# A change to a kernel

A Trainium2 kernel in Tile. Each change is traced through the code before it is run; then its result is given, and at the end why.

## The kernel

This version passes the check below.

~~~python
from collections import deque
from contextlib import ExitStack
import concourse.bass as bass
import concourse.tile as tile
from concourse import mybir
from concourse.masks import make_identity, make_upper_triangular
from concourse._compat import with_exitstack
F32 = mybir.dt.float32
BF16 = mybir.dt.bfloat16
I32 = mybir.dt.int32
AF = mybir.ActivationFunctionType
ALU = mybir.AluOpType
AX = mybir.AxisListType
PSUM = bass.MemoryType.PSUM
P = 128
TS = 16
SC = 4
NS = 2
NH = 4
@with_exitstack
def kernel_body(
    ctx: ExitStack,
    tc: tile.TileContext,
    x: bass.AP,
    h0: bass.AP,
    w_ih: bass.AP,
    w_hh: bass.AP,
    b_ih: bass.AP,
    b_hh: bass.AP,
    w_gate: bass.AP,
    w_gate_up: bass.AP,
    w_down: bass.AP,
    w_sh_gate_up: bass.AP,
    w_sh_down: bass.AP,
    out: bass.AP,
):
    nc = tc.nc
    B, T, D = x.shape
    G3 = w_ih.shape[1]
    E = w_gate.shape[1]
    IM = w_down.shape[1]
    ISH = w_sh_down.shape[0]
    NQ = D // P
    NB = T // TS
    NSH = ISH // IM
    NF = IM // P
    assert B * TS == P and D == 512 and G3 == 3 * D and IM == 256 and ISH % IM == 0
    NTOK = B * T
    NT = (2 * NTOK - E) // P + E
    NM = NTOK // P
    NW = NQ + NF
    assert NT <= P and E * NW == 2 * 2 * 3 * NQ
    const = ctx.enter_context(tc.tile_pool(name="const", bufs=1))
    wts = ctx.enter_context(tc.tile_pool(name="wts", bufs=1))
    xpool = ctx.enter_context(tc.tile_pool(name="xpool", bufs=3))
    state = ctx.enter_context(tc.tile_pool(name="state", bufs=1))
    two = ctx.enter_context(tc.tile_pool(name="two", bufs=2))
    three = ctx.enter_context(tc.tile_pool(name="three", bufs=3))
    dram = ctx.enter_context(tc.tile_pool(name="dram", bufs=1, space=bass.MemoryType.DRAM))
    ps_gru = ctx.enter_context(tc.tile_pool(name="ps_gru", bufs=1, space=PSUM))
    ps_mm = ctx.enter_context(tc.tile_pool(name="ps_mm", bufs=3, space=PSUM))
    ps_o = ctx.enter_context(tc.tile_pool(name="ps_o", bufs=2, space=PSUM))
    ctx.enter_context(tc.manual_schedule())
    x_tiles = {}
    NG = 4
    turns = [(j, c, slice(32 * j + TS * c, 32 * j + TS * (c + 1))) for j in range(4) for c in range(2)]
    def load_x(k):
        xt = xpool.tile([P, NG, P], F32, tag="x", name=f"x_{k}")
        v = x.rearrange("(g c) t (j m) -> j c t g m", c=2, j=4)
        for j, c, ps in turns:
            nc.sync.dma_start(xt[ps], v[j, c, k * TS : (k + 1) * TS])
        x_tiles[k] = xt
    def load_x_plain(k):
        xt = xpool.tile([P, D], F32, tag="x", name=f"x_{k}")
        nc.sync.dma_start(xt, x[:, k * TS : (k + 1) * TS, :])
        x_tiles[k] = xt
    def by_state(w):
        v = w.rearrange("(j q i) n -> j i q n", j=4, i=32)
        return [(slice(32 * j, 32 * j + 32), v[j]) for j in range(4)]
    we = wts.tile([P, E, NW, D], F32, name="we")
    wih = we[:, E - 2 : E].rearrange("p e w n -> p (e w n)").rearrange("p (q n) -> p q n", q=NQ)
    whh = we[:, E - 4 : E - 2].rearrange("p e w n -> p (e w n)").rearrange("p (q n) -> p q n", q=NQ)
    bias = const.tile([P, G3], F32, name="bias")
    bias_h = we[:, 0, 0:2].rearrange("p w n -> p (w n)")
    load_x_plain(0)
    for q in range(NQ):
        if q == NQ - 1:
            nc.sync.dma_start(bias, b_ih.partition_broadcast(P))
            nc.sync.dma_start(bias_h, b_hh[0 : 2 * D].partition_broadcast(P))
        nc.sync.dma_start(wih[:, q], w_ih.rearrange("(p q) n -> q p n", q=NQ)[q])
    load_x_plain(1)
    w_hh_v = w_hh.rearrange("(q p) n -> p q n", p=P)
    for g in (0, 2, 1):
        cols = slice(g * D, (g + 1) * D)
        nc.sync.dma_start(whh[:, :, cols], w_hh_v[:, :, cols])
    load_x(2)
    h = state.tile([P, NQ, 32], F32, name="h")
    nc.vector.memset(h, 0.0)
    h0v = h0.rearrange("b (q j i) -> b j q i", q=NQ, j=4)
    for j in range(4):
        nc.scalar.dma_start(h[32 * j : 32 * j + B], h0v[:, j])
    nc.scalar.activation(const.tile([P, 1], F32, name="warm"), h[:, 0, B : B + 1], AF.Sigmoid)
    wg = wts.tile([P, NQ, 32], F32, name="wg")
    nc.vector.memset(wg, 0.0)
    wsu = [wts.tile([P, NQ, 2, IM], F32, name=f"wsu_{c}") for c in range(NSH)]
    wsd = [wts.tile([P, NF, D], F32, name=f"wsd_{c}") for c in range(NSH)]
    loads = deque()
    def load(*parts):
        def issue():
            for tile_, src in parts:
                nc.gpsimd.dma_start(tile_, src)
        loads.append(issue)
    def load_shared():
        load((wg[:, :, 0:E], w_gate.rearrange("(q p) e -> p q e", p=P)))
        up = w_sh_gate_up.rearrange("d (two c f) -> two c d f", two=2, f=IM)
        down = w_sh_down.rearrange("(c f p) n -> c p f n", p=P, f=NF)
        for c in range(NSH):
            for two_i in range(2):
                src = up[two_i, c].rearrange("(q p) f -> p q f", p=P)
                for qs in (slice(0, NQ // 2), slice(NQ // 2, NQ)):
                    load((wsu[c][:, qs, two_i, :], src[:, qs]))
            for f in range(NF):
                load((wsd[c][:, f, :], down[c][:, f, :]))
    def load_expert(e):
        for ps, src in by_state(w_gate_up[e]):
            load((we[ps, e, 0:NQ, :], src))
        for f in range(NF):
            load((we[:, e, NQ + f, :], w_down[e, f * P : (f + 1) * P, :]))
    seeds = [const.tile([P, SC, 2 * P], F32, name=f"seeds_{i}") for i in range(NS)]
    seeds_n = [const.tile([P, SC, P], F32, name=f"seeds_n_{i}") for i in range(NS)]
    seed_hn = we[:, 0, 2, 0:P]
    states = [const.tile([P, NQ, 32], F32, name=f"hT_{i}") for i in range(NH)]
    nc.vector.memset(seeds[0], 0.0)
    ident = const.tile([P, P], F32, name="ident")
    make_identity(nc, ident)
    banks = {g: ps_gru.tile([P, D], F32, name=f"ps_{g}") for g in ("rn", "z", "x")}
    for bank in banks.values():
        nc.tensor.matmul(
            bank[:, 0 : 2 * P], seeds[0][:, 0, 0:P], seeds[0][:, 0], start=True, stop=True
        )
    gate_of = {"r": banks["rn"][:, 0:P], "n": banks["rn"][:, P : 2 * P], "z": banks["z"][:, 0:P]}
    xT_of = {}
    def turn_x_plain(k):
        ps = ps_o.tile([P, NQ, P], F32, tag="po", name=f"xTp_{k}")
        xt = x_tiles.pop(k)
        for q in range(NQ):
            nc.tensor.transpose(ps[:, q, :], xt.rearrange("p (m q) -> p q m", q=NQ)[:, q], ident)
        xT_of[k] = two.tile([P, NG, NQ, 32], F32, tag="xrT", name=f"xT_{k}")
        nc.vector.tensor_copy(
            xT_of[k].rearrange("p g q s -> p q g s"), ps.rearrange("p q (g s) -> p q g s", g=NG)
        )
    turn_x_plain(0)
    for st in [seed_hn, *seeds[1:], *states]:
        nc.vector.memset(st, 0.0)
    tri = const.tile([P, P], BF16, name="tri")
    make_upper_triangular(nc, tri, val=1.0, diag=False)
    ones = const.tile([P, P], BF16, name="ones")
    nc.gpsimd.memset(ones, 1.0)
    before = const.tile([P, E, E], F32, name="before")
    upto = const.tile([P, E, E], F32, name="upto")
    nc.gpsimd.memset(before, 0.0)
    nc.gpsimd.memset(upto, 0.0)
    for e in range(E):
        if e:
            nc.gpsimd.memset(before[:, e, 0:e], 1.0)
        nc.gpsimd.memset(upto[:, e, 0 : e + 1], 1.0)
    def counting(name, n, base, step, channel):
        i = const.tile([P, n], I32, name=f"{name}_i")
        nc.gpsimd.iota(i, [[step, n]], base=base, channel_multiplier=channel)
        f = const.tile([P, n], F32, name=name)
        nc.vector.tensor_copy(f, i)
        return f
    part = counting("part", 1, 0, 0, 1)
    first_place = counting("first_place", E, 0, NTOK, 0)
    full = counting("full", NM, 0, P, 0)
    behind = counting("behind", 1, P - 1, 0, -1)
    ahead = counting("ahead", 1, 1 - P, 0, 1)
    row_of = counting("row_of", 1, 0, 0, 1)
    seq_i = const.tile([P, 1], I32, name="seq_i")
    nc.gpsimd.iota(seq_i, [[0, 1]], base=0, channel_multiplier=1)
    nc.vector.tensor_scalar(seq_i, seq_i, TS.bit_length() - 1, None, ALU.arith_shift_right)
    nc.vector.tensor_scalar(seq_i, seq_i, T - TS, None, ALU.mult)
    nc.vector.tensor_tensor(row_of, row_of, seq_i, ALU.add)
    said_0 = const.tile([P, E, 2], F32, name="said_0")
    said = [const.tile([P, 2, 2], F32, name=f"said_{i}") for i in range(1, 3)]
    sel = const.tile([P, E], F32, name="sel")
    nc.vector.tensor_reduce(
        sel, ident.rearrange("p (q x) -> p x q", q=4)[:, 0:E, :], AX.X, ALU.add
    )
    gi = const.tile([P, 4, 3, P], F32, name="gi")
    gi_dram = [
        [
            dram.tile([4, B, TS, P], F32, name=f"gid_n_{i}"),
            dram.tile([4, B, TS, 2 * P], F32, name=f"gid_rz_{i}"),
        ]
        for i in range(NB)
    ]
    b_hn = b_hh[2 * D : G3].rearrange("(q j i) -> j q i", q=NQ, j=4)
    for j in range(4):
        nc.gpsimd.dma_start(
            seed_hn[32 * j : 32 * j + B].rearrange("b (q i) -> b q i", q=NQ),
            b_hn[j].partition_broadcast(B),
        )
    for tile_ in seeds_n:
        nc.gpsimd.tensor_copy(tile_, seed_hn.unsqueeze(1).broadcast_to([P, SC, P]))
    rows = dram.tile([B, T, D], F32, name="rows")
    listed = dram.tile([E * NM + 1, P, 2], F32, name="listed")
    vacant = we[:, 1, 0].rearrange("p (l v) -> p l v", v=2)[:, 0:P]
    lanes = we[:, 1, 1, 0:P].bitcast(I32)
    nc.gpsimd.iota(lanes, [[T, B], [1, TS]], base=0, channel_multiplier=0)
    nc.vector.memset(vacant[:, :, 1], 0.0)
    nc.vector.tensor_copy(vacant[:, :, 0], lanes)
    load((listed[0 : E * NM], vacant), (listed[E * NM : E * NM + 1], vacant[0:1]))
    spare = deque()
    def for_transposes(shape, name):
        spare.rotate(-1)
        n = shape[0] * (shape[1] if len(shape) > 1 else 1)
        bank = spare[0][:, 0:n]
        return bank if len(shape) == 1 else bank.rearrange("p (a b) -> p a b", b=shape[1])
    turned_x = {}
    def transpose_x(k):
        xT = two.tile([P, NG, NQ, 32], F32, tag="xrT", name=f"xT_{k}")
        nc.vector.transpose(
            xT.rearrange("p g q s -> p (g q s)"), x_tiles.pop(k).rearrange("p g (i q) -> p g q i", q=NQ)
        )
        xT_of[k] = xT
        if k + 1 < NB:
            load_x(k + 1)
    def multiply(ps, lhs, rhs, start, stop):
        for c in range(4):
            nc.tensor.matmul(
                ps[32 * c : 32 * c + 32],
                lhs(c),
                rhs,
                start=start,
                stop=stop,
                skip_group_check=True,
            )
    def columns(t_):
        return lambda c: t_[:, 32 * c : 32 * c + 32]
    WINDOW = 1.1
    afterwards = deque()
    class Piece:
        def __init__(self, issue, end=None, parts=NQ, cost=1, size=P):
            self.issue, self.end, self.parts, self.cost, self.size = issue, end, parts, cost, size
            self.done = 0
        def left(self):
            return (self.parts - self.done) * self.cost
        def run(self, room):
            a, b = self.done, self.parts
            if room is not None:
                b = min(b, a + int(room / self.cost + 0.5))
            if b > a or self.parts == 0:
                self.issue(slice(a * self.size, b * self.size))
            self.done = b
            if b == self.parts and self.end is not None:
                self.end()
            return (b - a) * self.cost
    def matmul_piece(issue, end=None):
        return Piece(issue, end)
    def afterward(cost, work):
        item = [cost, work]
        afterwards.append(item)
        def needed():
            while item in afterwards:
                afterwards.popleft()[1]()
        return needed
    held = deque(maxlen=3)
    def bank_of(shape, name):
        if len(held) == 3:
            for needed in held[0]:
                needed()
        readers = []
        held.append(readers)
        return ps_mm.tile(shape, F32, tag="mm", name=name), readers
    def catch_up(room):
        while afterwards and (room is None or afterwards[0][0] <= room):
            cost, work = afterwards.popleft()
            work()
            if room is not None:
                room -= cost
    def project(k, g):
        box = {}
        def issue(q, cols):
            if q == 0 and cols.start == 0:
                if k in turned_x:
                    turned_x.pop(k)()
                box["ps"], _ = bank_of([P, D], f"gip_{k}_{g}")
            multiply(
                box["ps"][:, cols],
                lambda c: xT_of[k][:, c, q, :],
                wih[:, q, g * D + cols.start : g * D + cols.stop],
                start=(q == 0 and cols.start == 0),
                stop=(q == NQ - 1 and cols.stop == D),
            )
        def by_group(t_):
            return t_.rearrange("p (q j i) -> p j q i", q=NQ, j=4)
        def end():
            to_gi = gi[:, :, g, :].rearrange("p j (q i) -> p j q i", q=NQ)
            bias_g = by_group(bias[:, g * D : (g + 1) * D])
            if k == 0:
                nc.vector.tensor_tensor(to_gi, by_group(box["ps"]), bias_g, ALU.add)
            else:
                nc.scalar.copy(to_gi, by_group(box["ps"]))
                nc.gpsimd.tensor_tensor(to_gi, to_gi, bias_g, ALU.add)
            if g > 0:
                to = gi_dram[k][g % 2].rearrange("j b t n -> (b t) j n")
                projected.add((k, "rzn"[g]))
                by = nc.sync if k else nc.scalar
                if g == 1:
                    by.dma_start(to.rearrange("p j (a n) -> p j a n", a=2), gi[:, :, 0:2, :])
                else:
                    by.dma_start(to, gi[:, :, 2, :])
        return [
            matmul_piece(lambda cols, q=q: issue(q, cols), end if q == NQ - 1 else None)
            for q in range(NQ)
        ]
    projected = set()
    def load_seeds(c, of="nz"):
        k, o = divmod(c * SC, TS)
        steps = slice(o, o + SC)
        for g in of:
            assert (k, g) in projected
            tile_, at_row, src = (
                (seeds_n[c % NS], B, gi_dram[k][0]) if g == "n" else (seeds[c % NS], 0, gi_dram[k][1])
            )
            for j in range(4):
                by = nc.sync if c else nc.scalar
                row = 32 * j + at_row
                by.dma_start(tile_[row : row + B], src[j, :, steps, :])
    def open_gate(n, g):
        if n >= T:
            return
        c, t = divmod(n, SC)
        if g == "n":
            src = seeds_n[c % NS][:, t]
        else:
            src = seeds[c % NS][:, t].rearrange("p (a n) -> p a n", a=2)[:, "rz".index(g)]
        nc.scalar.copy(gate_of[g], src)
    whh_v = whh.rearrange("p q (a k j i) -> p q j a k i", a=3, k=NQ, j=4)
    hc_of = {}
    def hc_of_block(k):
        return hc_of[k // 2][:, NG * (k % 2) : NG * (k % 2) + NG]
    turned_gates = {g: state.tile([P, NQ, 32], F32, name=f"{g}T") for g in "rnz"}
    hn = state.tile([P, NQ, B], F32, name="hn")
    last_hn = state.tile([P, 1], F32, name="last_hn")
    def step(n):
        k, t = divmod(n, TS)
        c, ts = divmod(n, SC)
        hT, new = states[n % NH], states[(n + 1) % NH][:, :, 0:B]
        for g, gates in (("rn", slice(0, 3, 2)), ("z", slice(1, 2))):
            n_ = len(g)
            for q in range(NQ):
                for j in range(4):
                    nc.tensor.matmul(
                        banks[g][32 * j : 32 * j + B, 0 : n_ * P].rearrange(
                            "b (a k i) -> b a k i", a=n_, k=NQ
                        ),
                        hT[:, q, 0:B],
                        whh_v[:, q, j, gates],
                        start=False,
                        stop=(q == NQ - 1),
                        skip_group_check=True,
                    )
        def turned(g):
            gT = turned_gates[g]
            nc.vector.transpose(gT.rearrange("p a b -> p (a b)"), gate_of[g])
            return gT
        r, nT = turned("r")[:, :, 0:B], turned("n")
        nc.scalar.activation(r, r, AF.Sigmoid)
        open_gate(n + 1, "r")
        open_gate(n + 1, "n")
        nc.vector.tensor_tensor(r, nT[:, :, 0:B], r, ALU.mult)
        nc.vector.tensor_tensor(r, nT[:, :, B : 2 * B], r, ALU.add)
        nn = r
        nc.scalar.activation(nn, nn, AF.Tanh)
        z = turned("z")[:, :, 0:B]
        nc.scalar.activation(z, z, AF.Sigmoid)
        open_gate(n + 1, "z")
        nc.vector.tensor_tensor(hn, hT[:, :, 0:B], nn, ALU.subtract)
        nc.gpsimd.tensor_copy(last_hn, hn[:, 0, 0:1])
        nc.vector.tensor_tensor(z, z, hn, ALU.mult)
        nc.vector.tensor_tensor(new, nn, z, ALU.add)
        if t == 0 and k % 2 == 0:
            hc_of[k // 2] = two.tile([P, 2 * NG, NQ, 32], F32, tag="hc", name=f"hc_{k // 2}")
        nc.scalar.copy(
            hc_of_block(k).rearrange("p g q (c t) -> p q g c t", t=TS)[:, :, :, :, t],
            new.rearrange("p q (g c) -> p q g c", c=2),
        )
    lg_of, rank_of, any_of, places_of, chosen, weight_of = {}, {}, {}, {}, {}, {}
    count = const.tile([P, E], BF16, name="count")
    def choose(k):
        hc = hc_of_block(k)
        ps = bank_of([P, P + E], f"lgp_{k}")[0]
        for q in range(NQ):
            nc.tensor.matmul(
                ps[32 * q : 32 * q + 32, 0:P], wg[:, q, :], hc[:, :, q, :], start=True, stop=True
            )
        parts = two.tile([P, P], F32, tag="parts", name=f"parts_{k}", bufs=1)
        nc.scalar.copy(parts, ps[:, 0:P])
        lg_of[k] = ps, parts
    def sum_logits(k):
        ps, parts = lg_of[k]
        multiply(ps[:, P : P + E], columns(parts), sel, start=True, stop=True)
        lg = two.tile([P, E], F32, tag="lg", name=f"lg_{k}")
        nc.scalar.copy(lg, ps[:, P : P + E])
        lg_of[k] = lg
    def order_experts(k):
        lg = lg_of[k]
        of_j = lg.unsqueeze(1).broadcast_to([P, E, E])
        of_e = lg.unsqueeze(2).broadcast_to([P, E, E])
        gt = two.tile([P, E, E], F32, tag="gt", name=f"gt_{k}", bufs=1)
        eq = two.tile([P, E, E], F32, tag="eq", name=f"eq_{k}", bufs=1)
        nc.vector.tensor_tensor(gt, of_j, of_e, ALU.is_gt)
        nc.vector.tensor_tensor(eq, of_j, of_e, ALU.is_equal)
        nc.vector.tensor_tensor(eq, eq, before, ALU.mult)
        nc.vector.tensor_tensor(gt, gt, eq, ALU.add)
        rank = two.tile([P, E], F32, tag="rank", name=f"rank_{k}")
        nc.vector.tensor_reduce(rank, gt, AX.X, ALU.add)
        rank_of[k] = rank
    def weigh(k):
        lg, rank = lg_of.pop(k), rank_of.pop(k)
        ch = two.tile([P, 2, E], F32, tag="ch", name=f"ch_{k}")
        for i in range(2):
            nc.vector.tensor_scalar(ch[:, i, :], rank, float(i), None, ALU.is_equal)
        any_ = two.tile([P, E], BF16, tag="any", name=f"any_{k}")
        nc.vector.tensor_tensor(any_, ch[:, 0, :], ch[:, 1, :], ALU.add)
        any_of[k] = any_
        gap8 = two.tile([P, E], F32, tag="gap8", name=f"gap8_{k}")
        nc.vector.tensor_tensor(gap8, ch[:, 0, :], ch[:, 1, :], ALU.subtract)
        nc.vector.tensor_tensor(gap8, gap8, lg, ALU.mult)
        gap = two.tile([P, 1], F32, tag="gap", name=f"gap_{k}")
        nc.vector.tensor_reduce(gap, gap8, AX.X, ALU.add)
        w2 = two.tile([P, 2], F32, tag="w2", name=f"w2_{k}")
        nc.scalar.activation(w2[:, 0:1], gap, AF.Sigmoid)
        nc.scalar.activation(w2[:, 1:2], gap, AF.Sigmoid, scale=-1.0)
        chosen[k] = ch
        weight_of[k] = w2
    def weigh_all(k):
        ch, w2 = chosen.pop(k), weight_of.pop(k)
        comb = said_0[:, :, 1]
        nc.vector.tensor_scalar(comb, ch[:, 0, :], w2[:, 0:1], None, ALU.mult)
        nc.vector.scalar_tensor_tensor(comb, ch[:, 1, :], w2[:, 1:2], comb, ALU.mult, ALU.add)
        nc.vector.tensor_scalar(
            said_0[:, :, 0], row_of.broadcast_to([P, E]), 0.0, None, ALU.add
        )
    def count_places(k):
        any_ = any_of[k]
        ps = bank_of([P, E], f"posp_{k}")[0]
        multiply(ps, columns(tri), any_, start=True, stop=(k == 0))
        if k:
            multiply(ps, columns(ones), count, start=False, stop=True)
        places_of[k] = ps
    def give_places(k):
        any_, ps = any_of.pop(k), places_of.pop(k)
        place = two.tile([P, E], F32, tag="place", name=f"place_{k}")
        nc.vector.tensor_tensor(place, ps, first_place, ALU.add)
        if k == 0:
            last = two.tile([P, E], F32, tag="last", name="last", bufs=1)
            nc.vector.tensor_scalar(last, any_, ahead, behind, ALU.mult, ALU.add)
            pl = two.tile([P, E], I32, tag="pl_0", name="pl_0", bufs=1)
            nc.vector.tensor_tensor(pl, place, last, ALU.add)
            nc.vector.tensor_copy(count, any_)
        else:
            ch, w2 = chosen.pop(k), weight_of.pop(k)
            nc.vector.tensor_tensor(ch, ch, place.unsqueeze(1).broadcast_to([P, 2, E]), ALU.mult)
            plf = two.tile([P, 2], F32, tag="plf", name=f"plf_{k}")
            nc.vector.tensor_reduce(plf, ch, AX.X, ALU.add)
            pl = two.tile([P, 2], I32, tag="pl", name=f"pl_{k}")
            nc.vector.tensor_copy(pl, plf)
            nc.vector.tensor_scalar(
                said[k % 2][:, :, 0], row_of.broadcast_to([P, 2]), float(k * TS), None, ALU.add
            )
            nc.vector.tensor_copy(said[k % 2][:, :, 1], w2)
            nc.vector.tensor_tensor(count, count, any_, ALU.add)
        places_of[k] = pl
    def enter(k, i):
        pl = places_of[k]
        nc.gpsimd.indirect_dma_start(
            out=listed.rearrange("r p v -> (r p) v"),
            out_offset=bass.IndirectOffsetOnAxis(ap=pl[:, i : i + 1], axis=0),
            in_=(said[k % 2] if k else said_0)[:, i, :],
            in_offset=None,
        )
    def send_rows(k):
        hr = two.tile([P, NG, P], F32, tag="y", name=f"hr_{k}")
        nc.vector.transpose(
            hr.rearrange("p g m -> p (g m)"), hc_of_block(k).rearrange("p g q s -> p (g q s)")
        )
        v = rows.rearrange("(g c) t (j m) -> j c t g m", c=2, j=4)
        for j, c, ps in turns:
            nc.sync.dma_start(v[j, c, k * TS : (k + 1) * TS], hr[ps])
    laid = {}
    def small(shape, tag, dtype=F32):
        return two.tile([P, *shape], dtype, tag=tag, name=tag, bufs=1)
    def lay_tiles(part_no):
        if part_no == 0:
            ps = bank_of([P, E], "cntp")[0]
            nc.tensor.matmul(ps, ones, count, start=True, stop=True)
            cnt = small([E], "cnt")
            nc.vector.tensor_copy(cnt, ps)
            more = small([E, NM], "parts")
            nc.vector.tensor_tensor(
                more,
                cnt.unsqueeze(2).broadcast_to([P, E, NM]),
                full.unsqueeze(1).broadcast_to([P, E, NM]),
                ALU.is_gt,
            )
            nt = small([E], "nte")
            nc.vector.tensor_reduce(nt, more, AX.X, ALU.add)
            ee = small([E, E], "ee")
            nc.vector.tensor_tensor(ee, upto, nt.unsqueeze(1).broadcast_to([P, E, E]), ALU.mult)
            cum = small([E], "cum")
            nc.vector.tensor_reduce(cum, ee, AX.X, ALU.add)
            past = small([E], "past")
            nc.vector.tensor_scalar(past, cum, part, None, ALU.is_le)
            ex = small([1], "ex")
            nc.vector.tensor_reduce(ex, past, AX.X, ALU.add)
            spread = small([NT + 1], "spread", BF16)
            nc.vector.tensor_scalar(spread[:, 0:NT], ident[:, 0:NT], ex, None, ALU.mult)
            nc.vector.tensor_tensor(spread[:, NT:], ident[:, 0:1], cum[:, E - 1 : E], ALU.mult)
            nc.vector.tensor_tensor(past, past, nt, ALU.mult)
            no = small([1], "no")
            nc.vector.tensor_reduce(no, past, AX.X, ALU.add)
            nc.vector.tensor_tensor(no, part, no, ALU.subtract)
            nc.vector.scalar_tensor_tensor(no, ex, float(NM), no, ALU.mult, ALU.add)
            at = small([1], "at", I32)
            nc.vector.tensor_scalar(at, no, float(E * NM), None, ALU.min)
            got = small([P, 2], "nT")
            nc.gpsimd.indirect_dma_start(
                out=got.rearrange("i p v -> i (p v)"),
                out_offset=None,
                in_=listed.rearrange("r p v -> r (p v)"),
                in_offset=bass.IndirectOffsetOnAxis(ap=at, axis=0),
            )
            laid.update(spread=spread, got=got)
        elif part_no == 1:
            ps = bank_of([P, NT + 1], "exp")[0]
            nc.tensor.matmul(ps, ones, laid["spread"], start=True, stop=True)
            steer = small([NT + 1], "steer", I32)
            nc.vector.tensor_scalar(steer[:, 0:NT], ps[:, 0:NT], float(E - 1), None, ALU.min)
            nc.vector.tensor_copy(steer[:, NT:], ps[:, NT:])
            laid["steer"] = steer
        else:
            ps = for_transposes([2, P], "listp")
            for v in range(2):
                nc.tensor.transpose(ps[:, v, :], laid["got"][:, :, v], ident)
            row = small([NT], "row", I32)
            nc.vector.tensor_copy(row, ps[:, 0, 0:NT])
            share = small([NT], "share")
            nc.vector.tensor_copy(share, ps[:, 1, 0:NT])
            laid.update(row=row, share=share)
    po_of = {}
    def gated(ps, act):
        nc.scalar.activation(act, ps[:, 0:IM], AF.Sigmoid)
        weighted(ps, act)
    def weighted(ps, act):
        nc.vector.tensor_tensor(act, ps[:, 0:IM], act, ALU.mult)
        nc.vector.tensor_tensor(act, ps[:, IM : 2 * IM], act, ALU.mult)
    def unit(name, box, lhs, w_up, w_down_, done, before_):
        def up(q):
            if q == 0:
                box["ps"] = bank_of([P, 2 * IM], f"gu_{name}")[0]
            nc.tensor.matmul(box["ps"], lhs(q), w_up(q), start=(q == 0), stop=(q == NQ - 1))
            if q == NQ - 1:
                up_end()
        def up_end():
            box["act"] = three.tile([P, IM], F32, tag="act", name=f"act_{name}")
            gated(box["ps"], box["act"])
        def turn():
            ps = for_transposes([NF, P], f"actTp_{name}")
            for f in range(NF):
                nc.tensor.transpose(ps[:, f, :], box["act"][:, f * P : (f + 1) * P], ident)
            actT = two.tile([P, NF, P], F32, tag="again", name=f"actT_{name}")
            nc.scalar.copy(actT, ps)
            box["actT"] = actT
        def down(f):
            done(f, box["actT"][:, f, :], w_down_(f))
        return (
            [before_],
            [lambda q=q: up(q) for q in range(NQ)],
            [turn],
            [lambda f=f: down(f) for f in range(NF)],
        )
    again, summed = {}, {}
    def load_again(k):
        again[k] = two.tile([P, D], F32, tag="again", name=f"again_{k}")
        nc.sync.dma_start(again[k], x[:, k * TS : (k + 1) * TS, :])
    def shared_unit(m, u, n):
        c, f = divmod(u, NF)
        box = {}
        def up(two_i, qs):
            if two_i == 0 and qs[0] == 0:
                box["ps"], box["readers"] = bank_of([P, 2, 2 * P], f"gu_s{u}_{m}")
            for q in qs:
                for g in range(4):
                    fs = slice(f * P + 32 * g, f * P + 32 * g + 32)
                    nc.tensor.matmul(
                        box["ps"][32 * g : 32 * g + 32, two_i, :],
                        wsu[c][:, q, two_i, fs],
                        hc_of[m][:, :, q, :],
                        start=(two_i == 0 and q == 0),
                        stop=(q == NQ - 1),
                        skip_group_check=True,
                    )
            if two_i == 1 and qs[-1] == NQ - 1:
                act = three.tile([P, 2 * P], F32, tag="act", name=f"act_s{u}_{m}")
                ps = box["ps"].rearrange("p two t -> p (two t)")
                nc.scalar.activation(act, ps[:, 0:IM], AF.Sigmoid)
                box["act"] = act
                box["gated"] = afterward(0.9, lambda: weighted(ps, act))
                box["readers"].append(box["gated"])
        def up_piece(two_i):
            return Piece(lambda qs: up(two_i, range(qs.start, qs.stop)), cost=2, size=1)
        def down(b, cols):
            k = 2 * m + b
            box["gated"]()
            if u == 0 and cols.start == 0:
                if k - 2 in summed:
                    summed.pop(k - 2)()
                po_of[k] = ps_o.tile([P, D], F32, tag="po", name=f"po_{k}")
            multiply(
                po_of[k][:, cols],
                columns(box["act"][:, b * P : (b + 1) * P]),
                wsd[c][:, f, cols],
                start=(u == 0 and cols.start == 0),
                stop=(u == n - 1 and cols.stop == D),
            )
            if u == n - 1 and cols.stop == D:
                summed[k] = afterward(0.66, lambda: add_up(k))
        def add_up(k):
            xt = again.pop(k)
            nc.vector.tensor_tensor(xt, po_of.pop(k), xt, ALU.add)
            nc.sync.dma_start(out[:, k * TS : (k + 1) * TS, :], xt)
        return (
            [up_piece(two_i) for two_i in range(2)],
            [matmul_piece(lambda cols, b=b: down(b, cols)) for b in range(2)],
        )
    xr_of = {}
    def fetch_rows(i):
        if i < NT:
            xr_of[i] = xpool.tile([P, D], F32, tag="x", name=f"xr_{i}")
            nc.gpsimd.indirect_dma_start(
                out=xr_of[i],
                out_offset=None,
                in_=rows.rearrange("b t d -> (b t) d"),
                in_offset=bass.IndirectOffsetOnAxis(ap=laid["row"][:, i : i + 1], axis=0),
            )
    def tile_unit(i):
        box = {}
        def before_():
            ps = for_transposes([NQ, P], f"xrTp_{i}")
            xr = xr_of.pop(i)
            for q in range(NQ):
                nc.tensor.transpose(ps[:, q, :], xr[:, q * P : (q + 1) * P], ident)
            xrT = two.tile([P, NQ, P], F32, tag="xrT", name=f"xrT_{i}")
            nc.scalar.copy(xrT, ps)
            box["xrT"] = xrT
            if i + 2 not in (always, always + 1):
                fetch_rows(i + 2)
        def weights(w):
            if "e" not in box:
                box["e"] = nc.values_load(
                    laid["steer"][0:1, i : i + 1],
                    engines=(mybir.EngineType.PE,),
                    min_val=0,
                    max_val=E - 1,
                )
            return we[:, bass.ds(box["e"], 1), w, :].rearrange("p o n -> p (o n)")
        def done(f, lhs, rhs):
            if f == 0:
                box["y"] = bank_of([P, D], f"yp_{i}")[0]
            nc.tensor.matmul(box["y"], lhs, rhs, start=(f == 0), stop=(f == NF - 1))
            if f == NF - 1:
                y = two.tile([P, D], F32, tag="y", name=f"y_{i}")
                nc.vector.tensor_scalar(
                    y, box["y"], laid["share"][:, i : i + 1], None, ALU.mult
                )
                nc.gpsimd.indirect_dma_start(
                    out=out.rearrange("b t d -> (b t) d"),
                    out_offset=bass.IndirectOffsetOnAxis(
                        ap=laid["row"][:, i : i + 1], axis=0
                    ),
                    in_=y,
                    in_offset=None,
                    compute_op=ALU.add,
                )
        return unit(
            f"t{i}",
            box,
            lambda q: box["xrT"][:, q, :],
            lambda q: weights(q),
            lambda f: weights(NQ + f),
            done,
            before_,
        )
    queue = deque()
    under_way = {"up": None, "turn": None}
    down_later = deque()
    def feed_shared(m, u):
        up, down = shared_unit(m, u, NSH * NF)
        queue.extend(up)
        down_later.append(down)
        if len(down_later) > 2:
            queue.extend(down_later.popleft())
    def run_tile(stages):
        last, oldest = under_way["up"], under_way["turn"]
        ups = last[1] if last else []
        for work in [
            *(stages[0] if stages else []),
            *ups[: NQ // 2],
            *(oldest[2] if oldest else []),
            *ups[NQ // 2 :],
            *(oldest[3] if oldest else []),
        ]:
            work()
        under_way.update(up=stages, turn=last)
    nc.vector.transpose(states[0].rearrange("p q b -> p (q b)"), h.rearrange("p q i -> p (q i)"))
    nc.vector.tensor_tensor(bias[:, 0 : 2 * D], bias[:, 0 : 2 * D], bias_h, ALU.add)
    first = [project(0, g) for g in range(3)]
    for q in range(NQ):
        for g in range(3):
            first[g][q].run(None)
    catch_up(None)
    load_seeds(0, "z")
    load_seeds(0, "n")
    load_shared()
    projections = deque()
    for k in range(1, NB):
        for g in range(3):
            projections.extend(project(k, g))
            if g == 0 and k + 1 < NB:
                projections.append(
                    Piece(lambda _: None, lambda k=k: turn_x_afterwards(k + 1), parts=0)
                )
    def turn_x_afterwards(k):
        turned_x[k] = afterward(1.1, lambda: transpose_x(k))
    turn_x_plain(1)
    for _ in range(NQ + NQ // 2):
        projections.popleft().run(None)
    catch_up(None)
    load_seeds(1)
    for g in gate_of:
        open_gate(0, g)
    for k in range(NB):
        at = {}
        def when(t, cost, busy, work):
            at.setdefault(t, []).append((cost, busy, work))
        if k > 0:
            steps_ = (
                (choose, 1, 0), (sum_logits, 0.5, 0), (order_experts, 0, 1.2), (weigh, 0, 1.0),
                (count_places, 0.5, 0), (give_places, 0, 1.2), (send_rows, 0, 0.75),
            )
            for t, (f, cost, busy) in enumerate(steps_):
                when(t, cost, busy, lambda f=f, k=k: f(k - 1))
            if k == 1:
                when(4, 0, 0.7, lambda k=k: weigh_all(k - 1))
            for i in range(2 if k > 1 else E):
                when(6 + i if k > 1 else 5 + 4 * i // 3, 0, 0, lambda k=k, i=i: enter(k - 1, i))
        if k > 1 and k % 2:
            for b in (3, 2):
                when(6, 0, 0, lambda k=k, b=b: load_again(k - b))
        if k == 2:
            for e in range(E - 4):
                load_expert(e)
        if k == NB - 1:
            for e in (E - 2, E - 1):
                load_expert(e)
        quota = 33 * NQ if k < 2 else sum(p.left() for p in projections) / max(1, NB - 1 - k)
        while projections and quota > 0:
            quota -= projections[0].left()
            queue.append(projections.popleft())
        assert k == NB - 1 or len(projections) <= 13 * (NB - 2 - k), "the next block's are made"
        if k > 1:
            half = NSH * NF // 2
            for u in range(half):
                feed_shared(k // 2 - 1, half * (k % 2) + u)
        all_of_it = sum(p.left() for p in queue)
        all_of_it += sum(cost for pieces in at.values() for cost, _, _ in pieces)
        spent = 0.0
        for t in range(TS):
            n = k * TS + t
            step(n)
            if (n + 1) % SC == 0 and n + 1 < T and (n + 1) // SC + NS - 1 < T // SC:
                load_seeds((n + 1) // SC + NS - 1)
            room = WINDOW
            for cost, busy, work in at.get(t, ()):
                work()
                spent += cost
                room -= busy
            catch_up(room)
            if loads and (k < 2 or k == NB - 1 or t % 2):
                loads.popleft()()
            due = all_of_it * (t + 1) / TS
            while queue and (queue[0].left() == 0 or due - spent >= 0.5 * queue[0].cost):
                spent += queue[0].run(due - spent)
                if queue[0].left() == 0:
                    queue.popleft()
        assert not queue
    catch_up(None)
    spare.extend(banks.values())
    k = NB - 1
    assert not loads
    for e in (E - 4, E - 3):
        load_expert(e)
    MM = NQ
    routing = [
        (0, choose), (MM, sum_logits), (2 * MM, order_experts), (2 * MM, weigh),
        (5 * MM, count_places), (5 * MM, give_places), (5 * MM, lambda k: enter(k, 0)), (5 * MM, lambda k: enter(k, 1)), (6 * MM, send_rows),
        (7 * MM, lambda k: lay_tiles(0)), (8 * MM, lambda k: load_again(k - 1)),
        (8 * MM, load_again), (14 * MM, lambda k: lay_tiles(1)),
        (22 * MM, lambda k: lay_tiles(2)),
        (22 * MM, lambda k: fetch_rows(0)), (22 * MM, lambda k: fetch_rows(1)),
    ]
    for u in range(NSH * NF):
        feed_shared(k // 2, u)
    while down_later:
        queue.extend(down_later.popleft())
    spent = 0.0
    while queue or routing:
        while routing and (spent >= routing[0][0] or not queue):
            routing.pop(0)[1](k)
        if queue:
            queue.popleft().run(None)
            spent += MM
            catch_up(None)
        if loads:
            loads.popleft()()
    assert not loads
    tiles = nc.values_load(laid["steer"][0:1, NT : NT + 1], min_val=1, max_val=NT)
    def run_tiles(first, last):
        for i in range(first, last):
            run_tile(tile_unit(i))
        for _ in range(2):
            run_tile(None)
        assert not any(under_way.values())
    always = NTOK * 2 // P + 3
    run_tiles(0, always)
    with tc.If(tiles > always):
        fetch_rows(always)
        fetch_rows(always + 1)
        run_tiles(always, NT)
_INS = [
    "x", "cond_2048", "L0_cond_W_ih", "L0_cond_W_hh", "L0_cond_b_ih", "L0_cond_b_hh",
    "L0_ffn_w_gate", "L0_ffn_w_gate_up", "L0_ffn_w_down", "L0_ffn_w_sh_gate_up", "L0_ffn_w_sh_down",
]
_OUTS = [((8, 256, 512), "float32")]
def kernel(**inputs):
    import numpy as _np
    import concourse.bacc as _bacc
    import concourse.tile as _tile
    from concourse import mybir as _mybir
    from concourse.bass_utils import run_bass_kernel_spmd as _run
    nc = _bacc.Bacc("TRN2", target_bir_lowering=False, num_devices=1)
    arrays, args = {}, []
    for name in _INS:
        a = _np.ascontiguousarray(inputs[name])
        arrays[f"in_{name}_dram"] = a
        args.append(nc.dram_tensor(f"in_{name}_dram", a.shape, _mybir.dt.from_np(a.dtype), kind="ExternalInput").ap())
    for i, (shape, dtype) in enumerate(_OUTS):
        dt = _mybir.dt.from_np(_np.dtype(dtype))
        args.append(nc.dram_tensor(f"out_{i}_dram", shape, dt, kind="ExternalOutput").ap())
    with _tile.TileContext(nc) as tc:
        kernel_body(tc, *args)
    r = _run(nc, [arrays], core_ids=[0])
    return r.results[0]["out_0_dram"]
~~~

## The check

Each version is built for the chip and then run in the instruction-level simulator with its race detector on. The run must end, and the outputs must be finite and agree with the reference within bounds. A version can fail by a data race, a semaphore race, a deadlock, NaN or inf, wrong values, a read of memory that it has not written, or a refusal by the build. The simulator fills memory that was never written with NaN and refuses most reads of bytes that still belong to an earlier tile. Tile gives a tile its slot at its first write; tiles of one tag take their slots in the order in which the code first writes them, while other ready work may be reordered; a deadlock over slots is found when the kernel is built.

## Change 1, to the kernel above

~~~diff
--- before.py
+++ after.py
@@ -121,11 +121,15 @@
                     load((wsu[c][:, qs, two_i, :], src[:, qs]))
             for f in range(NF):
                 load((wsd[c][:, f, :], down[c][:, f, :]))
-    def load_expert(e):
+    def load_up(e):
         for ps, src in by_state(w_gate_up[e]):
             load((we[ps, e, 0:NQ, :], src))
+    def load_down(e):
         for f in range(NF):
             load((we[:, e, NQ + f, :], w_down[e, f * P : (f + 1) * P, :]))
+    def load_expert(e):
+        load_up(e)
+        load_down(e)
     seeds = [const.tile([P, SC, 2 * P], F32, name=f"seeds_{i}") for i in range(NS)]
     seeds_n = [const.tile([P, SC, P], F32, name=f"seeds_n_{i}") for i in range(NS)]
     seed_hn = we[:, 0, 2, 0:P]
@@ -239,6 +243,7 @@
     def columns(t_):
         return lambda c: t_[:, 32 * c : 32 * c + 32]
     WINDOW = 1.1
+    PER_STEP = 2 * NQ
     afterwards = deque()
     class Piece:
         def __init__(self, issue, end=None, parts=NQ, cost=1, size=P):
@@ -249,7 +254,7 @@
         def run(self, room):
             a, b = self.done, self.parts
             if room is not None:
-                b = min(b, a + int(room / self.cost + 0.5))
+                b = min(b, a + int(room / self.cost))
             if b > a or self.parts == 0:
                 self.issue(slice(a * self.size, b * self.size))
             self.done = b
@@ -339,6 +344,12 @@
         nc.scalar.copy(gate_of[g], src)
     whh_v = whh.rearrange("p q (a k j i) -> p q j a k i", a=3, k=NQ, j=4)
     hc_of = {}
+    def new_hc(m):
+        if m % 3 == 2:
+            return we[:, 3, NQ:NW].rearrange("p w n -> p (w n)").rearrange(
+                "p (g q s) -> p g q s", g=2 * NG, q=NQ
+            )
+        return two.tile([P, 2 * NG, NQ, 32], F32, tag="hc", name=f"hc_{m}")
     def hc_of_block(k):
         return hc_of[k // 2][:, NG * (k % 2) : NG * (k % 2) + NG]
     turned_gates = {g: state.tile([P, NQ, 32], F32, name=f"{g}T") for g in "rnz"}
@@ -382,7 +393,7 @@
         nc.vector.tensor_tensor(z, z, hn, ALU.mult)
         nc.vector.tensor_tensor(new, nn, z, ALU.add)
         if t == 0 and k % 2 == 0:
-            hc_of[k // 2] = two.tile([P, 2 * NG, NQ, 32], F32, tag="hc", name=f"hc_{k // 2}")
+            hc_of[k // 2] = new_hc(k // 2)
         nc.scalar.copy(
             hc_of_block(k).rearrange("p g q (c t) -> p q g c t", t=TS)[:, :, :, :, t],
             new.rearrange("p q (g c) -> p q g c", c=2),
@@ -742,6 +753,7 @@
     load_seeds(1)
     for g in gate_of:
         open_gate(0, g)
+    due = spent = 0.0
     for k in range(NB):
         at = {}
         def when(t, cost, busy, work):
@@ -751,19 +763,22 @@
                 (choose, 1, 0), (sum_logits, 0.5, 0), (order_experts, 0, 1.2), (weigh, 0, 1.0),
                 (count_places, 0.5, 0), (give_places, 0, 1.2), (send_rows, 0, 0.75),
             )
+            late = int(k == 1)
             for t, (f, cost, busy) in enumerate(steps_):
-                when(t, cost, busy, lambda f=f, k=k: f(k - 1))
+                when(t + late, cost, busy, lambda f=f, k=k: f(k - 1))
             if k == 1:
-                when(4, 0, 0.7, lambda k=k: weigh_all(k - 1))
+                when(5, 0, 0.7, lambda k=k: weigh_all(k - 1))
             for i in range(2 if k > 1 else E):
-                when(6 + i if k > 1 else 5 + 4 * i // 3, 0, 0, lambda k=k, i=i: enter(k - 1, i))
+                when(6 + i if k > 1 else 6 + 9 * i // 7, 0, 0, lambda k=k, i=i: enter(k - 1, i))
         if k > 1 and k % 2:
             for b in (3, 2):
                 when(6, 0, 0, lambda k=k, b=b: load_again(k - b))
         if k == 2:
-            for e in range(E - 4):
+            for e in range(3):
                 load_expert(e)
+            load_up(3)
         if k == NB - 1:
+            load_down(3)
             for e in (E - 2, E - 1):
                 load_expert(e)
         quota = 33 * NQ if k < 2 else sum(p.left() for p in projections) / max(1, NB - 1 - k)
@@ -775,9 +790,6 @@
             half = NSH * NF // 2
             for u in range(half):
                 feed_shared(k // 2 - 1, half * (k % 2) + u)
-        all_of_it = sum(p.left() for p in queue)
-        all_of_it += sum(cost for pieces in at.values() for cost, _, _ in pieces)
-        spent = 0.0
         for t in range(TS):
             n = k * TS + t
             step(n)
@@ -791,12 +803,13 @@
             catch_up(room)
             if loads and (k < 2 or k == NB - 1 or t % 2):
                 loads.popleft()()
-            due = all_of_it * (t + 1) / TS
-            while queue and (queue[0].left() == 0 or due - spent >= 0.5 * queue[0].cost):
+            due += PER_STEP
+            while queue and (queue[0].left() == 0 or due - spent >= queue[0].cost):
                 spent += queue[0].run(due - spent)
                 if queue[0].left() == 0:
                     queue.popleft()
-        assert not queue
+            if not queue:
+                spent = due
     catch_up(None)
     spare.extend(banks.values())
     k = NB - 1
@@ -804,11 +817,12 @@
     for e in (E - 4, E - 3):
         load_expert(e)
     MM = NQ
+    behind_them = (8 + len(queue)) * MM
     routing = [
         (0, choose), (MM, sum_logits), (2 * MM, order_experts), (2 * MM, weigh),
         (5 * MM, count_places), (5 * MM, give_places), (5 * MM, lambda k: enter(k, 0)), (5 * MM, lambda k: enter(k, 1)), (6 * MM, send_rows),
-        (7 * MM, lambda k: lay_tiles(0)), (8 * MM, lambda k: load_again(k - 1)),
-        (8 * MM, load_again), (14 * MM, lambda k: lay_tiles(1)),
+        (7 * MM, lambda k: lay_tiles(0)), (behind_them, lambda k: load_again(k - 1)),
+        (behind_them, load_again), (14 * MM, lambda k: lay_tiles(1)),
         (22 * MM, lambda k: lay_tiles(2)),
         (22 * MM, lambda k: fetch_rows(0)), (22 * MM, lambda k: fetch_rows(1)),
     ]
~~~

### Trace

**Step 1. The diff, hunk by hunk.**
- `load_expert` is split into `load_up` (`we[:, e, 0:NQ]`) and `load_down` (`we[:, e, NQ:NW]`).
- `PER_STEP = 2 * NQ` is new, and `run` loses its `+ 0.5`.
- `new_hc(m)` puts hc for m % 3 == 2 into `we[:, 3, NQ:NW]`; the others keep tag `hc`, bufs 2.
- Block 0's routing moves one step later, and the `enter` times become `6 + 9*i//7`.
- At k == 2: experts 0 to 2 and the upper part of 3. At k == 15: the lower part of 3 first.
- `due` and `spent` now carry across blocks; `assert not queue` is gone.
- In the tail, `load_again` moves to `behind_them`.

**Step 2. Sizes.** D = 512, NQ = 4, NF = 2, NW = 6, so E = 48/6 = 8; NB = 16. The view `we[:, 3, 4:6]` is 2*512 = 1024 elements, and `g=8, q=4` leaves s = 32: 8*4*32 = 1024. The run is contiguous, so it has the pool tile's strides. Its users are a ScalarE write, PE moving reads and a VectorE transpose, all in SBUF with partitions from dim 0. These operands are legal.

**Step 3. Who else owns those bytes?** `whh` is `we[:, 4:6]`, `wih` is `we[:, 6:8]`; `bias_h` and `seed_hn` are in expert 0, `vacant` and `lanes` in expert 1. At k = 2 only `load_up(3)` touches expert 3, in w 0..3. `load_down(3)` comes at k = 15. m = 2 is written in blocks 4 and 5, m = 5 in blocks 10 and 11. Every t is copied before `choose` or a shared unit reads that data, so nothing unwritten is read.

**Step 4. Does the carried lag break a deadline?** ISH is not printed. The heaviest plausible reading is NSH = 4, which fits the 22-piece tail schedule; smaller values only empty the queue sooner. Per shared unit, the ups cost 2*4*2 = 16 and the downs 2*4 = 8. Capacity is 16*8 = 128 per block.
- Projections: 15*48 = 720, less the 20 run early (six pops, one of them the zero piece), leaves 700.
- k = 0: 132 queued, lag 4. k = 1: 132 plus 2 of routing, lag 10.
- k = 2: remaining 436/13 gives 9 pieces, 36. Shared work is 64 + 16 = 80, since two downs are held back. 10 + 118 - 128 = 0.
- k = 3 to 6: 36 + 96 + 2 = 134, lags 6, 12, 18, 24.
- k = 7 to 14: 32 + 96 + 2 = 130, lags 26 up to 40. k = 15: 98, lag 10.

**Step 5. `assert (k, g) in projected`.** Seeds of block k+1 are first loaded at t = 11 of block k, before that step's queue work. Block 1 needs 28 units; 88 have been granted. The last is block 15, completed by the pieces queued at k = 14: 38 old + 32 new = 70, plus 2 of routing. By the end of t = 10, 88 are granted. Block 14 needs only about 36 + 16 at k = 13. The assertion holds.

**Step 6. `wih` overwritten in block 15?** Expert 6 and 7 loads follow `load_down(3)`, from t = 2 of k = 15. Step 5 places the last projection near t = 8 or 9 of block 14. The reads precede the loads.

**Step 7. hc slots.** Tag `hc` is taken by m = 0, 1, 3, 4, 6, 7. m = 3 enters at k = 6 on m = 0's slot, whose last ups were fed at k = 3 with lag 6: done in k = 4. m = 4 at k = 8 replaces m = 1, done in k = 6. m = 6 at k = 12 replaces m = 3, done in k = 10. m = 7 at k = 14 replaces m = 4, fed through 11 with lag 34: done early in 12. In `we`, m = 5 at k = 10 replaces m = 2, fed through 7 with lag 26: done in 8. `load_down(3)` at k = 15 follows m = 5, fed through 13 with lag 38: done by about t = 5 of 14. No late reader remains, and Tile orders the overlapping accesses.

**Step 8. Slots of tag `again` (two).** Could `load_again` at t = 6 of an odd block precede `add_up` of the former pair? The former pair's last down comes 48 shared units into the even block. At k = 14: 38 + 32 + 48 + 2 = 120, t = 14. Then `afterwards` holds a 0.9 gate and two 0.66 sums; with room 1.1 they run at t = 15, then t = 0 and t = 1 of block 15. That is before t = 6. Earlier blocks have smaller lags.

**Step 9. Tail.** About 10 units are left, three pieces. Feeding appends up 0, down 6, up 1, down 7: eight pieces. `behind_them = (8 + len(queue)) * MM` is computed before feeding, so both `add_up(12)` and `add_up(13)` have run through `catch_up(None)`. It equals about 11*MM, between 7*MM and 14*MM, so the list stays ordered.

**Step 10. `run` with truncation.** Could a zero-part piece meet a negative room and set `done` to -1? Routing subtracts at most 1 before `due += 8`, from a remainder of at least 0; the loop only consumes whole costs. Room stays non-negative. Every other call has room at least equal to cost, so b > a. The costs 0.5, 1 and 2 are exact in floating point.

**Step 11. PSUM banks of tag `mm` (three).** New interleavings put `choose` or `count_places` amid a half-done projection or up. Sequence: A partial, lgp B, A ends, C opened in the same step, B read next step. The fourth bank D takes A's slot after A has ended. A bank covers 16 units and a step grants 8, so no second opening fits between. `held[0]` still forces the gate readers. Tag `act` follows FIFO order and does not change: down u precedes the end of up u+3.

**Step 12. Late routing of block 0.** choose to send_rows run at t = 1..7. `weigh_all` at t = 5 follows `weigh` at 4. `enter` times are 6, 7, 8, 9, 11, 12, 13, 15; `give_places` at t = 6 is appended before `enter`. All are inside the block, so all eight run.

**Step 13. Loads.** With NSH = 4, 26 loads drain in 32 steps; 22 from k = 2 at eight a block finish in block 4. At k = 15, 2 + 12 = 14 fit in 16 steps, so `assert not loads` holds. The tail's 12 fit in over 30 iterations.

**Step 14. Weighing.** No fault was found. The riskiest new access is hc for m = 5 in expert 3's lower half, under a queue that may lag. It is closed by `if k == NB - 1: load_down(3)`, a full block after the last fed reader, whose lag is under 5 steps. The residual doubt is the unprinted ISH and the narrow pacing margins. The forecast is a pass.

Verdict before the run: it passes the check (chance of passing: 87 in 100).

### Result

The version passed the check. It also gave the right result on a Trainium2 chip.

## Why change 1 passed

A near version deadlocked:

~~~text
DeadlockException: Deadlock detected!
Tile again_14_18315 (needed by I-18316, InstDMACopy from kernel.py::599) is waiting for a slot of tag 'again' of pool 'two' (bufs=2); all of that tag's slots are held by again_12_17513, again_13_17515.
If the tiles on a line above must be live at the same time, raise bufs= for their tag or give some of them another tag.
  line 877, in kernel: with _tile.TileContext(nc) as tc:
~~~

From that version to this one:

~~~diff
--- before.py
+++ after.py
@@ -797,5 +797,4 @@
                 load_seeds((n + 1) // SC + NS - 1)
             room = WINDOW
-            print('STEP',k,t,[round(c,2) for c,_ in afterwards],'left',sum(p.left() for p in queue),'proj',len(projections),'d-s',due-spent)
             for cost, busy, work in at.get(t, ()):
                 work()
@@ -819,9 +818,10 @@
         load_expert(e)
     MM = NQ
+    behind_them = (8 + len(queue)) * MM
     routing = [
         (0, choose), (MM, sum_logits), (2 * MM, order_experts), (2 * MM, weigh),
         (5 * MM, count_places), (5 * MM, give_places), (5 * MM, lambda k: enter(k, 0)), (5 * MM, lambda k: enter(k, 1)), (6 * MM, send_rows),
-        (7 * MM, lambda k: lay_tiles(0)), (8 * MM, lambda k: load_again(k - 1)),
-        (8 * MM, load_again), (14 * MM, lambda k: lay_tiles(1)),
+        (7 * MM, lambda k: lay_tiles(0)), (behind_them, lambda k: load_again(k - 1)),
+        (behind_them, load_again), (14 * MM, lambda k: lay_tiles(1)),
         (22 * MM, lambda k: lay_tiles(2)),
         (22 * MM, lambda k: fetch_rows(0)), (22 * MM, lambda k: fetch_rows(1)),
~~~

The place that could most easily break is the tail's use of tag `again`, which has two slots. They hold `again_12` and `again_13` until `add_up(12)` and `add_up(13)` are issued. Those are created by the last pair's final down pieces, held in `down_later` when the loop ends.

In the unchanged kernel `assert not queue` made the queue empty there. The first eight tail pieces were then up 0, down 6, up 1 and down 7, so `8 * MM` was late enough. The change lets `due` and `spent` carry over and drops that assertion, so old pieces can stand in front.

With three left over, which assumes NSH = 4, eight pieces end at the first half of up 1. Down 7 has not run. The near version asks for `again_14` at that point, and the message shows it waiting while `again_12` and `again_13` hold both slots. The tile's name fixes the call: the block loop asks for `load_again` of at most block 13 (`k - 2` at k = 15), so only the tail makes `again_14`. The differing lines change only that threshold and a print.

The version here counts the leftover before feeding: `behind_them = (8 + len(queue)) * MM`. When `spent` reaches it, down 7 has ended and `catch_up(None)` has issued both sums. The rule, that under `tc.manual_schedule()` a slot's last users on the engine that first writes the next tile of a full tag must be issued before that write, fits the message; the counts come from the code.

The trace in hindsight. Step 9 decided it: it listed up 0, down 6, up 1, down 7 behind the leftover and saw that `behind_them` waits for both sums. One detail of step 8 is off: at k = 14 the up before the last down ends at 38 + 32 + 2 + 16 + 8 + 16 = 112, t = 13, so its 0.9 gate runs at t = 14, and the two sums run at t = 15 and at t = 0 of block 15. That is one step earlier than the trace says, and its conclusion stands. The recount agrees: lags 4, 10, 0, then 6 to 24, 26 to 40 and 10; eleven steps grant 88; the last block's projections need 70 plus 2.

The counts of steps 4 to 8 and 13, and the three pieces of step 9, rest on NSH = 4, since ISH is not printed. The near deadlock supports a non-empty queue at the tail, as does the fix. Step 14 ranked the hc view in expert 3 as riskiest, while the near run points at `again`. The pass settles the pacing margins and the hc reuse for this input.

To carry over. When a change lets queued work spill past a point that used to guarantee an empty queue, recount every fixed threshold after that point, and check that the last users of each full tag are issued before its next tile.
